# A change to a kernel

A Trainium2 kernel in Tile for eight cores. Each change is traced through the code before it is run; then its result is given, and at the end why.

## The inputs

From the reference program:

~~~python
kernel_name = 'mk_adaln_d2_jaxref_r8_abd6d9'
~~~

The reference program's inputs, by name, type and shape, before any split over the cores:

~~~text
L0_attn_x: bfloat16 [1, 1024, 256]
L0_attn_Wq: bfloat16 [2048, 256]
L0_attn_Wk: bfloat16 [512, 256]
L0_attn_Wv: bfloat16 [512, 256]
L0_attn_Wo: bfloat16 [256, 2048]
L0_attn_q_scale: bfloat16 [128]
L0_attn_k_scale: bfloat16 [128]
L0_ffn_w_gate: bfloat16 [256, 64]
L0_ffn_w_shared_up: bfloat16 [256, 128]
L0_ffn_w_shared_down: bfloat16 [64, 256]
L0_ffn_w_up: bfloat16 [64, 256, 64]
L0_ffn_w_down: bfloat16 [64, 32, 256]
L0_c: bfloat16 [1, 256]
L0_wmod: bfloat16 [256, 1536]
L1_attn_log_A_diag: bfloat16 [128]
L1_attn_B_mat: bfloat16 [128, 256]
L1_attn_C_mat: bfloat16 [256, 128]
L1_attn_D_vec: bfloat16 [256]
L1_attn_ln_w: bfloat16 [256]
L1_attn_ln_b: bfloat16 [256]
L1_ffn_gate_weight: bfloat16 [8, 256]
L1_ffn_gate_up_proj: bfloat16 [8, 1024, 256]
L1_ffn_down_proj: bfloat16 [8, 256, 512]
L1_c: bfloat16 [1, 256]
L1_wmod: bfloat16 [256, 1536]
~~~

## The kernel

This version passes the check below.

~~~python
import numpy as np
import ml_dtypes
import concourse.bass as bass
import concourse.tile as tile
from concourse import mybir
BF = mybir.dt.bfloat16
F32 = mybir.dt.float32
H = mybir.dt.float16
I32 = mybir.dt.int32
A = mybir.AluOpType
AF = mybir.ActivationFunctionType
AX = mybir.AxisListType
ET = mybir.EngineType
ALL = ("core_a", "core_b", "hbm")
UNSAFE = 60.0 * 60.0 / 128.0
def input_shard_spec():
    return {
        "L0_attn_x": (None, ALL, None),
        "L0_attn_Wq": (ALL, None),
        "L0_attn_Wk": (("core_a", "core_b"), None),
        "L0_attn_Wv": (("core_a", "core_b"), None),
        "L0_attn_Wo": (None, ALL),
        "L0_ffn_w_up": (ALL, None, None),
        "L0_ffn_w_down": (ALL, None, None),
        "L1_ffn_gate_up_proj": (ALL, None, None),
        "L1_ffn_down_proj": (ALL, None, None),
    }
def _bf(a):
    return np.ascontiguousarray(a).astype(ml_dtypes.bfloat16)
ORDER = """
A1:P0 esel:G A0:P1 sq1.2:A sq1.1:A A6:P2 sq0.2:A sq0.1:A A2:P3 sq0.0:A sq1.0:A A4:P4 R0.0:A A3:P5 sq2.0:A B0:D
sq2.1:A A7:P6 R0.1:A sq3.0:A C0:P7 B1:D sq2.2:A A5:P1 sq3.2:A sq3.1:A Ce0:D wu:G C1:P0 sq4.2:A R1:A Ce1:D
mod0:P7 sq5.2:A B2:D sq5.0:A kk0:G S1.0:P0 sq6.1:A wub0:G sq6.0:A B3:D kk1:G C2:P3 sq4.0:A sq7.2:A Ce2:D
sq4.1:A C3:P5 sq6.2:A mod0e:D kk2:G S2.0:P3 sq5.1:A sq7.0:A wub1:G R2:A Ce3:D S2.1:P7 E2.0:A B4:D kk3:G
S3.0:P5 E2.1:A S3.1:P3 sq7.1:A M2:G B5:D C4:P7 E3.0:A PV2.0:P4 PV2.1:P wub2:G Ce4:D E3.1:A C5:P1 M3:G PV3.0:P5
wos:D PV2.2:P R3:A S4.0:P7 E1.0:A kk4:G Ce5:D PV3.1:P S4.1:P3 PV3.2:P B6:D E4.0:A kk5:G S5.2:P1 PV3.3:P E4.1:A
wub3:G S5.1:P0 M1:D M4:G B7:D PV4.0:P7 E5.2:A C6:P2 S5.0:P3 Ce6:D E5.1:A PV4.1:P PV1.0:P6 woT:P1 N3:D E5.0:A
kk6:G S6.1:P2 S6.0:P0 N2:D woTe:A C7:P5 M5:G PV5.0:P3 gbd:D E6.1:A PV1.1:P PV5.1:P T2:P4 N1:D S4.2:P1 E6.0:A
PV5.2:P gbp:P2 PV5.3:P Ce7:D PV4.2:P E4.2:A T1:P6 M6:G PV5.4:P silu1:A gbe:D Te2:A PV6.0:P0 S7.1:P1 Te1:D
PV6.1:P kk7:G wd:D S7.0:P5 E7.1:A S7.2:P2 wsd:D E7.0:A PV4.3:P wdb0:G S6.2:P4 silu1b:D PV4.4:P E7.2:A S0.0:P6
dD:D PV7.0:P1 PV5.5:P T3:P5 E0.0:A M7:D PV7.1:P S7.3:P2 E6.2:A Te3:D M0:D gT0:P6 N5:D E7.3:A PV7.2:P wdb1:G
PV0.0:P5 PV7.3:P S6.3:P4 gTe0:D PV7.4:P T5:P3 E6.3:A N0:D PV7.5:P PV6.2:P Te5:A PV7.6:P PV6.3:P N4:D PV7.7:P
W5:P2 gTb0:G PV6.4:P N7:D T0:P6 We5:A PV6.5:P T4:P4 PV6.6:P Te0:D W1:P3 Te4:D T7:P5 N6:D W0:P7 We1:A W4:P2
Te7:D gTb1:G T6:P1 We0:D W2:P6 We4:A Te6:D W7:P4 We2:D W3:P3 We7:D W6:P0 gT1:P5 We3:D We6:A gT3:P7 gTe1:D
gT2:P2 gTe3:D gTb2:G gTe2:D
"""
class Plan:
    ENGINES = {"P": "PE", "A": "ACT", "D": "DVE", "G": "POOL"}
    def __init__(self):
        self.ops = {}
    def op(self, name, fn, deps=(), take=None):
        assert name not in self.ops
        self.ops[name] = (fn, deps, take)
    def emit(self, order):
        bank, done = {}, set()
        for entry in order.split():
            name, where = entry.split(":")
            fn, deps, take = self.ops[name]
            assert done.issuperset(deps), name
            if take:
                bank[take] = int(where[1:])
            fn(self.ENGINES[where[0]], bank)
            done.add(name)
        assert len(done) == len(self.ops)
def kernel(tc, ins, outs):
    nc = tc.nc
    out = outs[0]
    I = ins
    V, S_, P_, G = nc.vector, nc.scalar, nc.tensor, nc.gpsimd
    tri_np = np.triu(np.ones((128, 128), np.float32))
    tab_d = nc.inline_tensor(_bf(np.concatenate([np.eye(128), tri_np, (tri_np - 1) * 30000.0], axis=1)), name="tab")
    expo = np.zeros((8, 16), np.float32)
    flag = np.zeros((8, 8, 128), np.float32)
    for me in range(8):
        for r in range(me):
            expo[me, r] = 128.0 * (me - 1 - r)
            expo[me, 8 + r] = 1.0
            flag[me, r, :] = 1.0
    expo_d = nc.inline_tensor(expo, name="expo_tab")
    flag_d = nc.inline_tensor(_bf(flag.reshape(8, 1024)), name="flag_tab")
    iota_d = nc.inline_tensor(np.tile(np.arange(1, 129, dtype=np.float32)[None, :], (128, 1)), name="iota_tab")
    with (
        tc.sbuf_pool(name="sb", bufs=1) as p,
        tc.psum_pool(name="ps", bufs=1) as pp,
    ):
        made = {}
        def T(shape, dt, name, bufs=None):
            if bufs is not None:
                return p.tile(shape, dt, name=name, tag=name, bufs=bufs)
            if name not in made:
                made[name] = p.tile(shape, dt, name=name)
            return made[name]
        BANKS = {"q": [0, 1, 2], "s": [3, 4], "o": [5], "t": [6], "w": [7]}
        turn = dict.fromkeys(BANKS, 0)
        def PB(b, shape=(128, 512), dt=F32):
            return pp.tile(list(shape), dt, name=f"b{b}", tag=f"b{b}", bufs=1)
        def PS(tag, shape=(128, 512), dt=F32):
            turn[tag] += 1
            return PB(BANKS[tag][turn[tag] % len(BANKS[tag])], shape, dt)
        dma = nc.sync.dma_start
        dmb = nc.scalar.dma_start
        hT_all = T([128, 8, 2, 128], H, "hT_all")
        a2a_r = T([128, 8, 256], H, "a2a_r")
        WU = T([128, 8, 4, 256], BF, "WU")
        WD = T([128, 8, 2, 256], BF, "WD")
        GT = T([128, 8, 8, 2, 128], BF, "GT")
        DT = T([128, 8, 4, 256], BF, "DT")
        cnt_r = T([1, 8, 64], H, "cnt_r")
        st_r = T([128, 8], F32, "st_r")
        fin_r = T([128, 8, 256], BF, "fin_r")
        flg_r = T([1, 8], F32, "flg_r")
        with (
            tc.collective(
                replica_groups=[list(range(8))],
                shared_outs=[hT_all[:], a2a_r[:], WU[:], WD[:], GT[:], DT[:], cnt_r[:], st_r[:], fin_r[:], flg_r[:]],
                sems=16,
            ) as cc,
            tc.manual_schedule(),
        ):
            sems = cc.sems
            x_bf = T([128, 256], BF, "x")
            dma(out=x_bf[:], in_=I["L0_attn_x"][0, :, :])
            cT = T([128, 2, 2], BF, "cT")
            dmb(out=cT[:, 0, :], in_=I["L0_c"][0, :].rearrange("(k p) -> p k", p=128))
            wmod = [T([128, 2, 1536], BF, f"wmod{l}") for l in range(2)]
            wsrc = [I[f"L{l}_wmod"][:, :].rearrange("(k p) f -> p k f", p=128) for l in range(2)]
            dma(out=wmod[0][:, :, 0:512], in_=wsrc[0][:, :, 0:512])
            tab = T([128, 384], BF, "tab")
            dma(out=tab[:], in_=tab_d[:, :])
            S_.preload_act_table_set("natural_log_exp_and_others")
            ident, tri, negl = tab[:, 0:128], tab[:, 128:256], tab[:, 256:384]
            wq_n = T([128, 2, 256], BF, "wq")
            wk_n = T([128, 256], BF, "wk")
            wv_n = T([128, 256], BF, "wv")
            dma(out=wq_n[:], in_=I["L0_attn_Wq"][:, :].rearrange("(h p) f -> p h f", p=128))
            dma(out=wk_n[:], in_=I["L0_attn_Wk"][:, :])
            dma(out=wv_n[:], in_=I["L0_attn_Wv"][:, :])
            qk_col = T([128, 2], BF, "qk_col")
            dma(out=qk_col[:, 0:1], in_=I["L0_attn_q_scale"][:].unsqueeze(1))
            dma(out=qk_col[:, 1:2], in_=I["L0_attn_k_scale"][:].unsqueeze(1))
            gu_n = T([128, 8, 256], BF, "gu")
            wo_n = T([128, 2, 256], BF, "wo")
            dn_n = T([128, 2, 512], BF, "dn")
            wup_n = T([128, 8, 2, 64], BF, "wup_n")
            wdn_n = T([128, 2, 256], BF, "wdn_n")
            zer = T([128, 512], BF, "zer")
            V.memset(zer[:], 0.0)
            eps5 = T([128, 1], F32, "eps5")
            V.memset(eps5[:], 1e-5)
            eps6 = T([128, 1], F32, "eps6")
            V.memset(eps6[:], 1e-6)
            ones = T([128, 128], H, "ones")
            V.memset(ones[:], 1.0)
            qkvn = T([128, 8, 516], H, "qkvn")
            G.memset(qkvn[:, :, 512:513], 1.0)
            v1 = qkvn[:, :, 384:513]
            rqk = [T([128, 2, 4], F32, f"rqk{a}") for a in range(4)]
            for a in range(4):
                G.memset(rqk[a][:], 1.0)
            def warm(k, b=6):
                ps = PB(b)
                for i in range(k):
                    P_.matmul(ps[:], lhsT=zer[:, 0:128], rhs=zer[:], start=(i == 0), stop=(i == k - 1))
            def rstd(src, dst, eps, scale=1.0):
                S_.activation(out=dst, in_=src, func=AF.Ln, scale=scale, bias=eps)
                S_.activation(out=dst, in_=dst, func=AF.Exp, scale=-0.5)
            def ln_stats(src):
                st = T([128, 6], F32, "bst", bufs=2)
                V.bn_stats(out=st[:], in_=src)
                mv = T([128, 2], F32, "mv", bufs=2)
                V.bn_aggr(out=mv[:], in_=st[:])
                rs = T([128, 1], F32, "rs", bufs=2)
                rstd(mv[:, 1:2], rs[:], eps5[:])
                return mv, rs
            def ln_apply(src, mv, rs, stride2=False):
                xh = T([128, 2, 128], H, "xh", bufs=2)
                v = src.rearrange("p (d k) -> p k d", k=2) if stride2 else src.rearrange("p (k d) -> p k d", k=2)
                for k in range(2):
                    V.tensor_scalar(out=xh[:, k, :], in0=v[:, k, :], scalar1=mv[:, 0:1], scalar2=rs[:], op0=A.subtract, op1=A.mult)
                return xh
            def mod_T(xh, mcol, js, jc, name, act):
                hT = T([128, 2, 128], H, name)
                pts = [PS("t", (128, 128), H), PS("q", (128, 128), H)]
                for k in range(2):
                    P_.transpose(pts[k][:], xh[:, k, :], identh[:])
                for k in range(2):
                    if k == 1 or not act:
                        V.tensor_scalar(
                            out=hT[:, k, :], in0=pts[k][:], scalar1=mcol[:, jc + k : jc + k + 1],
                            scalar2=mcol[:, js + k : js + k + 1], op0=A.mult, op1=A.add)
                    else:
                        S_.activation(out=hT[:, k, :], in_=pts[k][:], func=AF.Identity,
                                      scale=mcol[:, jc + k : jc + k + 1], bias=mcol[:, js + k : js + k + 1])
                return hT
            cshl = T([128, 2, 2, 2], H, "cshl")
            exc = T([128, 2, 2], F32, "exc")
            def silu_hi(l):
                V.tensor_scalar(out=exc[:, l, :], in0=exc[:, l, :], scalar1=1.0, scalar2=None, op0=A.add)
                V.reciprocal(out=exc[:, l, :], in_=exc[:, l, :])
                V.tensor_tensor(out=cshl[:, l, :, 0], in0=exc[:, l, :], in1=cT[:, l, :], op=A.mult)
            def silu_lo(l, e):
                e.tensor_tensor(out=exc[:, l, :], in0=exc[:, l, :], in1=cT[:, l, :], op=A.mult)
                e.tensor_tensor(out=cshl[:, l, :, 1], in0=exc[:, l, :], in1=cshl[:, l, :, 0], op=A.subtract)
            def mod_mm(l, blocks, ps):
                for j, (b, st) in enumerate(blocks):
                    for kc in range(2):
                        w = wmod[l][:, kc, b : b + 128 * st : st]
                        P_.matmul(ps[:, 2 * j : 2 * j + 2], lhsT=w, rhs=cshl[:, l, kc, :], start=(kc == 0), stop=(kc == 1))
            def mod_cols(l, blocks, name):
                ps = PS("w")
                mod_mm(l, blocks, ps)
                m = T([128, len(blocks)], F32, name)
                V.tensor_reduce(out=m[:], in_=ps[:, 0 : 2 * len(blocks)].rearrange("p (a b) -> p a b", b=2), op=A.add, axis=AX.X)
                return m
            def guard(src, name):
                w = src.shape[-1]
                t = T([128, w], F32, f"gt{w}", bufs=1)
                g = T([128, w], F32, name)
                V.tensor_scalar(out=t[:], in0=src, scalar1=0.0, scalar2=None, op0=A.is_ge)
                V.scalar_tensor_tensor(out=g[:], in0=t[:], scalar=0.5, in1=src, op0=A.subtract, op1=A.mult)
                V.tensor_scalar(out=g[:], in0=g[:], scalar1=0.125, scalar2=4.0, op0=A.max, op1=A.mult)
                V.scalar_tensor_tensor(out=g[:], in0=t[:], scalar=0.5, in1=g[:], op0=A.subtract, op1=A.mult)
                return g
            def row_of(cols, tag, e, name):
                w = len(cols)
                dg = T([128, w, 128], H, name)
                for j, c in enumerate(cols):
                    e.tensor_scalar(out=dg[:, j, :], in0=ident, scalar1=c, scalar2=None, op0=A.mult)
                ps = PS(tag)
                P_.matmul(ps[:, 0 : 128 * w], lhsT=ones[:], rhs=dg[:].rearrange("p a f -> p (a f)"), start=True, stop=True)
                return ps
            warm(6)
            S_.activation(out=exc[:, 0, :], in_=cT[:, 0, :], func=AF.Exp, scale=-1.0)
            st0 = T([128, 6], F32, "bst", bufs=2)
            V.bn_stats(out=st0[:], in_=x_bf[:])
            mv = T([128, 2], F32, "mv", bufs=2)
            V.bn_aggr(out=mv[:], in_=st0[:])
            rs = T([128, 1], F32, "rs", bufs=2)
            rstd(mv[:, 1:2], rs[:], eps5[:])
            silu_hi(0)
            xh = ln_apply(x_bf[:], mv, rs)
            identh = T([128, 128], H, "identh")
            V.tensor_copy(out=identh[:], in_=ident)
            ps = PS("w")
            for j in range(4):
                for kc in range(2):
                    P_.matmul(ps[:, j : j + 1], lhsT=wmod[0][:, kc, 128 * j : 128 * j + 128], rhs=cshl[:, 0, kc, 0:1], start=(kc == 0), stop=(kc == 1))
            mc0 = T([128, 4], F32, "mc0")
            V.tensor_copy(out=mc0[:, 0:2], in_=ps[:, 0:2])
            V.tensor_scalar(out=mc0[:, 2:4], in0=ps[:, 2:4], scalar1=1.0, scalar2=None, op0=A.add)
            hT_own = mod_T(xh, mc0, 0, 2, "hT_own", True)
            inc = cc.remote_dma_broadcast_einops(hT_all[:], hT_own[:], remote_sem=sems[0], repeat="R p k t -> S p R k t")
            cc.wait_inc(sems[0], inc, acquire=[hT_all[:]])
            silu_lo(0, G)
            hold = T([1, 1], H, "hold")
            dma(out=hold[:], in_=hT_own[0:1, 0, 0:1])
            dma(out=wmod[0][:, :, 512:1536], in_=wsrc[0][:, :, 512:1536])
            dma(out=wo_n[:], in_=I["L0_attn_Wo"][:, :].rearrange("(a p) f -> p a f", p=128))
            dma(out=wdn_n[:], in_=I["L0_ffn_w_down"][:, :, :].rearrange("e h d -> (e h) d").rearrange("(g p) d -> p g d", p=128))
            dma(out=wup_n[:], in_=I["L0_ffn_w_up"][:, :, :].rearrange("e (p k) h -> p e k h", p=128))
            dma(out=gu_n[:], in_=I["L1_ffn_gate_up_proj"][0, :, :].rearrange("(a p) f -> p a f", p=128))
            dma(out=cT[:, 1, :], in_=I["L1_c"][0, :].rearrange("(k p) -> p k", p=128))
            dma(out=wmod[1][:], in_=wsrc[1])
            dma(out=dn_n[:], in_=I["L1_ffn_down_proj"][0, :, :].rearrange("(a p) f -> p a f", p=128))
            cols3 = T([128, 3, 2], BF, "cols3")
            for j, nm in enumerate(["L1_attn_D_vec", "L1_attn_ln_w", "L1_attn_ln_b"]):
                dma(out=cols3[:, j, :], in_=I[nm][:].rearrange("(k p) -> p k", p=128))
            bm_n = T([128, 256], BF, "bm")
            dma(out=bm_n[:], in_=I["L1_attn_B_mat"][:, :])
            cm_n = T([128, 2, 128], BF, "cm")
            dma(out=cm_n[:], in_=I["L1_attn_C_mat"][:, :].rearrange("(a p) f -> p a f", p=128))
            gw_n = T([8, 256], BF, "gw")
            dma(out=gw_n[:], in_=I["L1_ffn_gate_weight"][:, :])
            logA = T([128, 1], BF, "logA")
            dma(out=logA[:], in_=I["L1_attn_log_A_diag"][:].unsqueeze(1))
            iot = T([128, 128], F32, "iot")
            dma(out=iot[:], in_=iota_d[:, :])
            wgate = T([128, 2, 64], BF, "wgate")
            dma(out=wgate[:], in_=I["L0_ffn_w_gate"][:, :].rearrange("(p k) f -> p k f", p=128))
            wsu = T([128, 2, 128], BF, "wsu")
            dma(out=wsu[:], in_=I["L0_ffn_w_shared_up"][:, :].rearrange("(p k) f -> p k f", p=128))
            wsd_n = T([64, 256], BF, "wsd_n")
            dma(out=wsd_n[:], in_=I["L0_ffn_w_shared_down"][:, :])
            pid = nc.sync.partition_id()
            flagt = T([1, 1024], BF, "flag")
            dma(out=flagt[:], in_=flag_d[bass.ds(pid, 1), :])
            expot = T([128, 16], F32, "expot")
            dma(out=expot[:], in_=expo_d[bass.ds(pid, 1), :].to_broadcast([128, 16]))
            def tr4(dst, srcs, act, tag="s"):
                ps = PS(tag, (128, 4, 128), BF)
                for i, s in enumerate(srcs):
                    P_.transpose(ps[:, i, :], s, ident)
                if act:
                    S_.activation(out=dst, in_=ps[:], func=AF.Copy)
                else:
                    V.tensor_copy(out=dst, in_=ps[:])
            wT = T([128, 2, 512], BF, "wT")
            for kc in range(2):
                c = slice(128 * kc, 128 * kc + 128)
                tr4(wT[:, kc, :], [wq_n[:, 0, c], wq_n[:, 1, c], wk_n[:, c], wv_n[:, c]], kc == 1)
            gT = T([128, 8, 2, 128], BF, "gT")
            wcol = T([128, 1], F32, "wcol")
            G.tensor_tensor(out=wcol[:], in0=qk_col[:, 0:1], in1=qk_col[:, 1:2], op=A.mult)
            G.tensor_scalar(out=wcol[:], in0=wcol[:], scalar1=float(1.0 / np.sqrt(128.0)), scalar2=None, op0=A.mult)
            warm(9)
            tot = [0, 0]
            def bc_gT(a):
                tot[0] += cc.remote_dma_broadcast_einops(GT[:, :, a : a + 1], gT[:, a : a + 1], remote_sem=sems[4], repeat="R p a k i -> S p R a k i")
            def bc_dT(dT, a):
                tot[1] += cc.remote_dma_broadcast_einops(DT[:, :, a : a + 1], dT[:, a : a + 1], remote_sem=sems[5], repeat="R p a d -> S p R a d")
            qkT = T([128, 8, 3, 128], H, "qkT")
            woT = T([128, 2, 256], H, "woT")
            send = T([128, 8, 256], H, "send")
            kk = T([128, 8, 128], BF, "kk")
            pl = Plan()
            live = {}
            def copy(e, out, in_):
                if e == "ACT":
                    S_.activation(out=out, in_=in_, func=AF.Copy)
                else:
                    V.tensor_copy(out=out, in_=in_)
            def f_A(tb):
                def f(e, bank):
                    ps = live["q", tb] = PB(bank[f"q{tb}"])
                    for kc in range(2):
                        P_.matmul(ps[:], lhsT=hT_all[:, tb, kc, :], rhs=wT[:, kc, :], start=(kc == 0), stop=(kc == 1))
                return f
            def f_sq(tb, j):
                def f(e, bank):
                    jk = T([128, 128], BF, "jk", bufs=2)
                    S_.activation(out=jk[:], in_=live["q", tb][:, 128 * j : 128 * j + 128], func=AF.Square,
                                  accum_out=rqk[tb // 2][:, tb % 2, j : j + 1])
                return f
            def f_R(a, one=False):
                def f(e, bank):
                    r = rqk[a // 2][:, a % 2, 0:3] if one else rqk[a][:, :, 0:3]
                    rstd(r, r, eps6[:], 1.0 / 128.0)
                return f
            def f_B(tb):
                def f(e, bank):
                    V.tensor_tensor(out=qkvn[:, tb, 0:512].rearrange("p (a f) -> p a f", a=4),
                                    in0=live.pop(("q", tb))[:].rearrange("p (a f) -> p a f", a=4),
                                    in1=rqk[tb // 2][:, tb % 2, :].unsqueeze(2).to_broadcast([128, 4, 128]), op=A.mult)
                return f
            def f_C(tb):
                def f(e, bank):
                    ps = live["c", tb] = PB(bank[f"c{tb}"], (128, 3, 128), H)
                    for j in range(3):
                        P_.transpose(ps[:, j, :], qkvn[:, tb, 128 * j : 128 * j + 128], identh[:])
                return f
            def f_Ce(tb):
                def f(e, bank):
                    ps = live.pop(("c", tb))
                    copy(e, qkT[:, tb, 0:2, :], ps[:, 0:2, :])
                    if e == "ACT":
                        S_.activation(out=qkT[:, tb, 2, :], in_=ps[:, 2, :], func=AF.Copy, scale=wcol[:])
                    else:
                        V.tensor_scalar(out=qkT[:, tb, 2, :], in0=ps[:, 2, :], scalar1=wcol[:], scalar2=None, op0=A.mult)
                return f
            def f_kk(tb):
                return lambda e, bank: G.tensor_tensor(out=kk[:, tb, :], in0=qkT[:, tb, 2, :], in1=qkT[:, tb, 2, :], op=A.mult)
            def order(tb):
                return [tb] + list(range(tb))
            def f_S(tb, c):
                sbs = order(tb)[2 * c : 2 * c + 2]
                def f(e, bank):
                    live["P", tb] = T([128, tb + 1, 2, 128], BF, f"P{tb}")
                    ps = live["s", tb, c] = PB(bank[f"s{tb}.{c}"], (128, 2, 2, 128))
                    for j, sb in enumerate(sbs):
                        P_.matmul(ps[:, j], lhsT=qkT[:, sb, 2, :], rhs=qkT[:, tb, 0:2, :], start=True, stop=True)
                return f
            def f_E(tb, c):
                w = len(order(tb)[2 * c : 2 * c + 2])
                def f(e, bank):
                    ps = live.pop(("s", tb, c))
                    S_.activation(out=live["P", tb][:, 2 * c : 2 * c + w], in_=ps[:, 0:w], func=AF.Exp)
                return f
            def f_M(tb):
                def f(e, bank):
                    P = live["P", tb]
                    (G if e == "POOL" else V).tensor_tensor(out=P[:, 0], in0=P[:, 0], in1=tri.unsqueeze(1).to_broadcast([128, 2, 128]), op=A.mult)
                return f
            def f_PV(tb, i, j, last):
                def f(e, bank):
                    if i == 0:
                        live["o", tb] = PB(bank[f"o{tb}"], (128, 2, 132))
                    ps, P = live["o", tb], live["P", tb]
                    for h in range(2):
                        P_.matmul(ps[:, h, 0:129], lhsT=P[:, j, h, :], rhs=v1[:, order(tb)[j], 0:129],
                                  start=(i == 0 and h == 0), stop=last, skip_group_check=True)
                return f
            def f_N(tb):
                def f(e, bank):
                    ps = live.pop(("o", tb))
                    rc = T([128, 2, 1], F32, "rc", bufs=4)
                    V.reciprocal(out=rc[:], in_=ps[:, :, 128:129])
                    o = T([128, 2, 128], H, "o", bufs=4)
                    V.tensor_tensor(out=o[:], in0=ps[:, :, 0:128], in1=rc[:].to_broadcast([128, 2, 128]), op=A.mult)
                    live["n", tb] = o
                return f
            def f_T(tb):
                def f(e, bank):
                    o = live.pop(("n", tb))
                    ps = live["t", tb] = PB(bank[f"t{tb}"], (128, 2, 128), H)
                    for h in range(2):
                        P_.transpose(ps[:, h, :], o[:, h, :], identh[:])
                return f
            def f_Te(tb):
                def f(e, bank):
                    t = live["u", tb] = T([128, 2, 128], H, "oT", bufs=5)
                    copy(e, t[:], live.pop(("t", tb))[:])
                return f
            def f_W(tb):
                def f(e, bank):
                    t = live.pop(("u", tb))
                    ps = live["w", tb] = PB(bank[f"w{tb}"], (128, 256))
                    for h in range(2):
                        P_.matmul(ps[:], lhsT=t[:, h, :], rhs=woT[:, h, :], start=(h == 0), stop=(h == 1))
                return f
            def f_We(tb):
                return lambda e, bank: copy(e, send[:, tb, :], live.pop(("w", tb))[:])
            mc0b = T([128, 8], F32, "mc0b")
            cols0 = [(512, 1), (640, 1), (1280, 1), (1408, 1), (768, 2), (769, 2), (1024, 2), (1025, 2)]
            wos = T([128, 2, 256], H, "wos")
            gb0 = T([128, 256], BF, "gb0")
            wu = T([128, 4, 256], BF, "wu")
            wd = T([128, 2, 256], BF, "wd")
            wsd = T([64, 256], BF, "wsd")
            dD = T([128, 2, 128], H, "dD")
            dp1 = T([128, 2], F32, "dp1")
            esel = T([64, 64, 32], H, "esel")
            dg0 = T([128, 2, 128], H, "dg0")
            def f_mod0(e, bank):
                ps = live["mod0"] = PB(bank["mod0"])
                mod_mm(0, cols0, ps)
            def f_mod0e(e, bank):
                V.tensor_reduce(out=mc0b[:], in_=live["mod0"][:, 0:16].rearrange("p (a b) -> p a b", b=2), op=A.add, axis=AX.X)
                V.tensor_scalar(out=mc0b[:, 6:8], in0=mc0b[:, 6:8], scalar1=1.0, scalar2=None, op0=A.add)
                live["g0"] = guard(mc0b[:, 0:4], "g0c")
            def f_wos(e, bank):
                for a in range(2):
                    V.tensor_scalar(out=wos[:, a, :], in0=wo_n[:, a, :], scalar1=live["g0"][:, a : a + 1], scalar2=None, op0=A.mult)
            def f_woT(e, bank):
                ps = live["woT"] = PB(bank["woT"], (128, 2, 2, 128), H)
                for h in range(2):
                    for a in range(2):
                        P_.transpose(ps[:, h, a, :], wos[:, a, 128 * h : 128 * h + 128], identh[:])
            def f_woTe(e, bank):
                copy(e, woT[:], live["woT"][:].rearrange("p h a f -> p h (a f)"))
            def f_gbd(e, bank):
                for j in range(2):
                    V.tensor_scalar(out=dg0[:, j, :], in0=ident, scalar1=live["g0"][:, 2 + j : 3 + j], scalar2=None, op0=A.mult)
            def f_gbp(e, bank):
                ps = live["gb"] = PB(bank["gb"], (128, 256))
                P_.matmul(ps[:], lhsT=ones[:], rhs=dg0[:].rearrange("p a f -> p (a f)"), start=True, stop=True)
            def f_wu(e, bank):
                G.tensor_copy(out=wu[:].rearrange("p c (e h) -> p c e h", e=8),
                              in_=wup_n[:].rearrange("p e k (a h) -> p (k a) e h", a=2))
            tw = [0, 0]
            def f_wub(c):
                def f(e, bank):
                    tw[0] += cc.remote_dma_broadcast_einops(WU[:, :, c : c + 1], wu[:, c : c + 1], remote_sem=sems[1], repeat="R p c f -> S p R c f")
                return f
            def f_wd(e, bank):
                V.tensor_tensor(out=wd[:], in0=wdn_n[:], in1=gb0[:].unsqueeze(1).to_broadcast([128, 2, 256]), op=A.mult)
            def f_wdb(c):
                def f(e, bank):
                    tw[1] += cc.remote_dma_broadcast_einops(WD[:, :, c : c + 1], wd[:, c : c + 1], remote_sem=sems[2], repeat="R p c f -> S p R c f")
                return f
            def f_silu1(e, bank):
                S_.activation(out=exc[:, 1, :], in_=cT[:, 1, :], func=AF.Exp, scale=-1.0)
            def f_silu1b(e, bank):
                silu_hi(1)
                silu_lo(1, V)
            def f_dD(e, bank):
                V.tensor_scalar(out=dp1[:], in0=cols3[:, 0, :], scalar1=1.0, scalar2=None, op0=A.add)
                for k in range(2):
                    V.tensor_scalar(out=dD[:, k, :], in0=ident, scalar1=dp1[:, k : k + 1], scalar2=None, op0=A.mult)
            def f_gT(a):
                def f(e, bank):
                    ps = live["gT", a] = PB(bank[f"gT{a}"], (128, 4, 128), BF)
                    for i in range(4):
                        P_.transpose(ps[:, i, :], gu_n[:, 2 * a + i // 2, 128 * (i % 2) : 128 * (i % 2) + 128], ident)
                return f
            def f_gTe(a):
                return lambda e, bank: copy(e, gT[:, 2 * a : 2 * a + 2].rearrange("p a b f -> p (a b) f"), live["gT", a][:])
            for tb in range(8):
                pl.op(f"A{tb}", f_A(tb), take=f"q{tb}")
                for j in range(3):
                    pl.op(f"sq{tb}.{j}", f_sq(tb, j), [f"A{tb}"])
                if tb < 2:
                    pl.op(f"R0.{tb}", f_R(tb, True), [f"sq{tb}.{j}" for j in range(3)])
                elif tb % 2:
                    pl.op(f"R{tb // 2}", f_R(tb // 2), [f"sq{t}.{j}" for t in (tb - 1, tb) for j in range(3)])
            for tb in range(8):
                pl.op(f"B{tb}", f_B(tb), [f"R0.{tb}" if tb < 2 else f"R{tb // 2}"])
                pl.op(f"C{tb}", f_C(tb), [f"B{tb}"], take=f"c{tb}")
                pl.op(f"Ce{tb}", f_Ce(tb), [f"C{tb}"])
                pl.op(f"kk{tb}", f_kk(tb), [f"Ce{tb}"])
            pl.op("mod0", f_mod0, take="mod0")
            pl.op("mod0e", f_mod0e, ["mod0"])
            pl.op("wos", f_wos, ["mod0e"])
            pl.op("woT", f_woT, ["wos"], take="woT")
            pl.op("woTe", f_woTe, ["woT"])
            pl.op("gbd", f_gbd, ["mod0e"])
            pl.op("gbp", f_gbp, ["gbd"], take="gb")
            pl.op("gbe", lambda e, bank: copy(e, gb0[:], live["gb"][:]), ["gbp"])
            pl.op("wu", f_wu)
            prev = "wu"
            for c in range(4):
                pl.op(f"wub{c}", f_wub(c), [prev])
                prev = f"wub{c}"
            pl.op("wd", f_wd, ["gbe"])
            for c in range(2):
                pl.op(f"wdb{c}", f_wdb(c), ["wd", prev])
                prev = f"wdb{c}"
            pl.op("wsd", lambda e, bank: V.tensor_tensor(out=wsd[:], in0=wsd_n[:], in1=gb0[0:64, :], op=A.mult), ["gbe"])
            pl.op("silu1", f_silu1)
            pl.op("silu1b", f_silu1b, ["silu1"])
            pl.op("dD", f_dD)
            pl.op("esel", lambda e, bank: G.tensor_copy(out=esel[:], in_=ident[0:64, 0:64].unsqueeze(2).to_broadcast([64, 64, 32])))
            for a in range(4):
                pl.op(f"gT{a}", f_gT(a), take=f"gT{a}")
                pl.op(f"gTe{a}", f_gTe(a), [f"gT{a}"])
            for a in range(3):
                pl.op(f"gTb{a}", lambda e, bank, a=a: bc_gT(a), [f"gTe{a // 2}", prev])
                prev = f"gTb{a}"
            for tb in range(8):
                sbs = order(tb)
                for c in range((len(sbs) + 1) // 2):
                    w = min(2, len(sbs) - 2 * c)
                    pl.op(f"S{tb}.{c}", f_S(tb, c), [f"Ce{x}" for x in sorted({tb, *sbs[2 * c : 2 * c + w]})], take=f"s{tb}.{c}")
                    pl.op(f"E{tb}.{c}", f_E(tb, c), [f"S{tb}.{c}"])
                    if c == 0:
                        pl.op(f"M{tb}", f_M(tb), [f"E{tb}.0"])
                js = list(range(1, len(sbs))) + [0]
                prev = None
                for i, j in enumerate(js):
                    pl.op(f"PV{tb}.{i}", f_PV(tb, i, j, i == tb), ([f"E{tb}.{j // 2}"] if j else [f"M{tb}"]) + ([prev] if prev else []),
                          take=None if i else f"o{tb}")
                    prev = f"PV{tb}.{i}"
                pl.op(f"N{tb}", f_N(tb), [prev])
                pl.op(f"T{tb}", f_T(tb), [f"N{tb}"], take=f"t{tb}")
                pl.op(f"Te{tb}", f_Te(tb), [f"T{tb}"])
                pl.op(f"W{tb}", f_W(tb), [f"Te{tb}", "woTe"], take=f"w{tb}")
                pl.op(f"We{tb}", f_We(tb), [f"W{tb}"])
            pl.emit(ORDER)
            cc.wait_inc(sems[1], tw[0], acquire=[WU[:]])
            cc.wait_inc(sems[2], tw[1], acquire=[WD[:]])
            def range_flag():
                ps = PS("w")
                for b in range(8):
                    P_.matmul(ps[:, b : b + 1], lhsT=kk[:, b, :], rhs=ones[:, 0:1], start=True, stop=True)
                mx = T([128, 1], BF, "kmx")
                V.tensor_reduce(out=mx[:], in_=ps[:, 0:8], op=A.max, axis=AX.X)
                pt = PS("t", (1, 128), BF)
                P_.transpose(pt[:], mx[:], ident)
                fl = T([1, 1], F32, "kfl")
                V.tensor_reduce(out=fl[:], in_=pt[:], op=A.max, axis=AX.X)
                return fl
            def safe_attention():
                for tb in range(8):
                    o = T([128, 2, 128], H, "o", bufs=4)
                    ns = tb + 1
                    for h in range(2):
                        sps = [PS("s", (128, 4, 128)) for _ in range((ns + 3) // 4)]
                        m2 = T([128, 2], F32, "fm2", bufs=2)
                        for c, ps in enumerate(sps):
                            w = min(4, ns - 4 * c)
                            last = c == len(sps) - 1
                            P_.matmul(ps[:, 0:w, :], lhsT=qkT[:, tb, h, :], rhs=qkT[:, 4 * c : 4 * c + w, 2, :], start=True, stop=not last, skip_group_check=True)
                            if last:
                                P_.matmul(ps[:, w - 1, :], lhsT=negl, rhs=ident, start=False, stop=True, skip_group_check=True)
                            V.tensor_reduce(out=m2[:, c : c + 1], in_=ps[:, 0:w, :].rearrange("p a f -> p (a f)"), op=A.max, axis=AX.X)
                        nm = T([128, 1], F32, "fnm", bufs=2)
                        V.tensor_reduce(out=nm[:], in_=m2[:, 0 : len(sps)], op=A.max, axis=AX.X)
                        V.tensor_scalar(out=nm[:], in0=nm[:], scalar1=-1.0, scalar2=None, op0=A.mult)
                        pp2 = T([128, 8, 2, 128], BF, "P7")
                        pf, pT = pp2[:, :, 0, :], pp2[:, :, 1, :]
                        for c, ps in enumerate(sps):
                            w = min(4, ns - 4 * c)
                            S_.activation(out=pf[:, 4 * c : 4 * c + w, :], in_=ps[:, 0:w, :], func=AF.Exp, bias=nm[:])
                        for c in range(len(sps)):
                            w = min(4, ns - 4 * c)
                            ps = PS("q", (128, 4, 128), BF)
                            for j in range(w):
                                P_.transpose(ps[:, j, :], pf[:, 4 * c + j, :], ident)
                            V.tensor_copy(out=pT[:, 4 * c : 4 * c + w, :], in_=ps[:, 0:w, :])
                        ps = PS("o", (128, 132))
                        for j in range(ns):
                            P_.matmul(ps[:, 0:129], lhsT=pT[:, j, :], rhs=v1[:, j, 0:129], start=(j == 0), stop=(j == ns - 1))
                        rc = T([128, 1], F32, "frc", bufs=2)
                        V.reciprocal(out=rc[:], in_=ps[:, 128:129])
                        V.tensor_scalar(out=o[:, h, :], in0=ps[:, 0:128], scalar1=rc[:], scalar2=None, op0=A.mult)
                    live["n", tb] = o
                    bank = {f"t{tb}": 6, f"w{tb}": 7}
                    f_T(tb)("PE", bank)
                    f_Te(tb)("DVE", bank)
                    f_W(tb)("PE", bank)
                    f_We(tb)("ACT", bank)
            K = {}
            def prep():
                fl = range_flag()
                inc = cc.remote_dma_broadcast_einops(flg_r[:], fl[:], remote_sem=sems[9], repeat="R p f -> S p (R f)")
                cc.wait_inc(sems[9], inc, acquire=[flg_r[:]])
                mc1 = mod_cols(1, [(128 * j, 1) for j in (0, 1, 2, 3, 6, 7, 8, 9, 10, 11, 4, 5)], "mc1")
                V.tensor_scalar(out=mc1[:, 2:4], in0=mc1[:, 2:4], scalar1=1.0, scalar2=None, op0=A.add)
                V.tensor_scalar(out=mc1[:, 6:8], in0=mc1[:, 6:8], scalar1=1.0, scalar2=None, op0=A.add)
                K["mc1"] = mc1
                g = guard(mc1[:, 8:12], "g1c")
                K["gb1"] = g
                bT = T([128, 2, 128], BF, "bT")
                cmT = T([128, 2, 128], BF, "cmT")
                gwT = T([128, 2, 8], BF, "gwT")
                ps = PS("s", (128, 4, 128), BF)
                for k in range(2):
                    P_.transpose(ps[:, k, :], bm_n[:, 128 * k : 128 * k + 128], ident)
                    P_.transpose(ps[:, 2 + k, :], cm_n[:, k, :], ident)
                S_.activation(out=bT[:], in_=ps[:, 0:2, :], func=AF.Copy)
                S_.activation(out=cmT[:], in_=ps[:, 2:4, :], func=AF.Copy)
                ps = PS("s", (128, 2, 8), BF)
                for k in range(2):
                    P_.transpose(ps[:, k, :], gw_n[:, 128 * k : 128 * k + 128], ident[0:8, 0:8])
                S_.activation(out=gwT[:], in_=ps[:], func=AF.Copy)
                negA = T([128, 1], F32, "negA")
                S_.activation(out=negA[:], in_=logA[:], func=AF.Exp)
                S_.activation(out=negA[:], in_=negA[:], func=AF.Copy, scale=-1.0)
                apow = T([128, 128], F32, "apow")
                S_.activation(out=apow[:], in_=iot[:], func=AF.Exp, scale=negA[:])
                coef = T([128, 8], F32, "coef")
                S_.activation(out=coef[:], in_=expot[:, 0:8], func=AF.Exp, scale=negA[:])
                G.tensor_tensor(out=coef[:], in0=coef[:], in1=expot[:, 8:16], op=A.mult)
                gl = T([128, 4], F32, "gl")
                G.tensor_tensor(out=gl[:, 0:2], in0=g[:, 2:4], in1=cols3[:, 1, :], op=A.mult)
                G.tensor_tensor(out=gl[:, 2:4], in0=g[:, 2:4], in1=cols3[:, 2, :], op=A.mult)
                K.update(bT=bT, cmT=cmT, gwT=gwT, apow=apow, coef=coef, gl=gl)
            def rest(again, se):
                inc = cc.remote_dma_broadcast_einops(a2a_r[:], send[:], remote_sem=se[0], rearrange="R p S f -> S p R f")
                cc.wait_inc(se[0], inc, acquire=[a2a_r[:]])
                if not again:
                    warm(4)
                    prep()
                bT, cmT, gwT, apow, coef, mc1 = (K[k] for k in ("bT", "cmT", "gwT", "apow", "coef", "mc1"))
                x1p = PS("o")
                P_.matmul(x1p[:, 0:256], lhsT=ident, rhs=x_bf[:], start=True, stop=False)
                for r in range(8):
                    P_.matmul(x1p[:, 0:256], lhsT=identh[:], rhs=a2a_r[:, r, :], start=False, stop=(r == 7))
                warm(7)
                mv, rs = ln_stats(x1p[:, 0:256])
                xh = ln_apply(x1p[:, 0:256], mv, rs, True)
                S_.preload_act_table_set("silu_and_others")
                hT2 = mod_T(xh, mc0b, 4, 6, "hT2", False)
                x1h = T([128, 2, 256], H, "x1h")
                S_.activation(out=x1h[:, 0, :], in_=x1p[:, 0:256], func=AF.Copy)
                lg = PS("t")
                for k in range(2):
                    P_.matmul(lg[:, 0:64], lhsT=hT2[:, k, :], rhs=wgate[:, k, :], start=(k == 0), stop=(k == 1))
                top = T([128, 8], F32, "top")
                V.max(out=top[:], in_=lg[:, 0:64])
                mask = T([128, 64], BF, "mask")
                V.tensor_scalar(out=mask[:], in0=lg[:, 0:64], scalar1=top[:, 5:6], scalar2=None, op0=A.is_ge)
                th = T([128, 64], F32, "th")
                S_.activation(out=th[:], in_=lg[:, 0:64], func=AF.Tanh, scale=0.5)
                shp = PB(7, (64, 2, 128))
                for a in range(2):
                    for k in range(2):
                        P_.matmul(shp[:, a, :], lhsT=wsu[:, k, 64 * a : 64 * a + 64], rhs=hT2[:, k, :], start=(k == 0), stop=(k == 1))
                hhs, ups, wps0 = {}, {}, {}
                UB = [(0, 1), (2, 3), (4, 7), (0, 1)]
                def moe0_mm(q, off, js=range(4)):
                    if (q, off) not in ups:
                        ups[q, off] = PB(UB[q][off], (128, 4, 128))
                    ps = ups[q, off]
                    for j in js:
                        g = 4 * q + j
                        for k in range(2):
                            P_.matmul(ps[:, j, :], lhsT=WU[:, g // 2, 2 * k + off, 128 * (g % 2) : 128 * (g % 2) + 128], rhs=hT2[:, k, :], start=(k == 0), stop=(k == 1))
                def moe0_h(q):
                    sg = T([128, 4, 128], H, "sg", bufs=2)
                    S_.activation(out=sg[:], in_=ups[q, 0][:], func=AF.Silu)
                    hh = T([128, 4, 128], H, "hh", bufs=4)
                    V.tensor_tensor(out=hh[:], in0=sg[:], in1=ups[q, 1][:], op=A.mult)
                    hhs[q] = hh
                def moe0_wp(q, b):
                    ps = wps0[q] = PB(b, (128, 4, 128))
                    for j in range(4):
                        g = 4 * q + j
                        P_.matmul(ps[:, j, :], lhsT=esel[:, 4 * g : 4 * g + 4, :], rhs=wtT[:], start=True, stop=True)
                def moe0_hw(q):
                    w = wps0[q]
                    if q % 2 == 0:
                        w = T([128, 4, 128], H, "ws", bufs=2)
                        S_.activation(out=w[:], in_=wps0[q][:], func=AF.Copy)
                    return lambda: V.tensor_tensor(out=hhs[q][:], in0=hhs[q][:], in1=w[:], op=A.mult)
                def moe0_dn(q, last):
                    for j in range(4):
                        g = 4 * q + j
                        P_.matmul(f_ps[:, 0:256], lhsT=hhs[q][:, j, :], rhs=WD[:, g // 2, g % 2, :], start=False, stop=(last and j == 3))
                moe0_mm(0, 0, [0, 1])
                cps = PB(6)
                P_.matmul(cps[0:1, 0:64], lhsT=ones[:, 0:1], rhs=mask[:], start=True, stop=True)
                cnt = T([1, 64], H, "cnt")
                V.tensor_copy(out=cnt[:], in_=cps[0:1, 0:64])
                inc = cc.remote_dma_broadcast_einops(cnt_r[:], cnt[:], remote_sem=se[1], repeat="R p f -> S p R f")
                cc.wait_inc(se[1], inc, acquire=[cnt_r[:]])
                sel8 = send[0:8, :, 128:256]
                G.tensor_copy(out=sel8, in_=ident[0:8, 0:8].unsqueeze(2).to_broadcast([8, 8, 128]))
                if not again:
                    dns = T([128, 2, 512], BF, "dns")
                    bc_gT(3)
                    bc_gT(4)
                    for a in range(2):
                        G.tensor_scalar(out=dns[:, a, :], in0=dn_n[:, a, :], scalar1=K["gb1"][:, a : a + 1], scalar2=None, op0=A.mult)
                    for a in range(5, 8):
                        bc_gT(a)
                moe0_mm(0, 0, [2, 3])
                moe0_mm(0, 1)
                shg = T([64, 128], H, "shg")
                S_.activation(out=shg[:], in_=shp[:, 1, :], func=AF.Silu)
                shh = T([64, 128], H, "shh")
                V.tensor_tensor(out=shh[:], in0=shg[:], in1=shp[:, 0, :], op=A.mult)
                moe0_h(0)
                sel = T([128, 64], F32, "sel")
                ssum = T([128, 1], F32, "ssum")
                V.scalar_tensor_tensor(out=sel[:], in0=th[:], scalar=1.0, in1=mask[:], op0=A.add, op1=A.mult, accum_out=ssum[:])
                V.reciprocal(out=ssum[:], in_=ssum[:])
                moe0_mm(1, 0)
                moe0_mm(1, 1)
                moe0_h(1)
                V.tensor_tensor(out=x1h[:, 1, :], in0=x1p[:, 0:256], in1=x1h[:, 0, :], op=A.subtract)
                moe0_mm(2, 0)
                moe0_mm(2, 1)
                pos = PB(6)
                P_.matmul(pos[:, 0:64], lhsT=tri, rhs=mask[:], start=True, stop=False)
                for r in range(8):
                    P_.matmul(pos[:, 0:64], lhsT=flagt[:, 128 * r : 128 * r + 128], rhs=cnt_r[:, r, :], start=False, stop=(r == 7))
                val = T([128, 64], F32, "val")
                V.tensor_scalar(out=val[:], in0=pos[:, 0:64], scalar1=128.5, scalar2=ssum[:], op0=A.is_lt, op1=A.mult)
                wt = T([128, 64], H, "wt")
                V.tensor_tensor(out=wt[:], in0=val[:], in1=sel[:], op=A.mult)
                moe0_h(2)
                moe0_mm(3, 0)
                moe0_mm(3, 1)
                f_ps = PB(5)
                for k in range(2):
                    P_.matmul(f_ps[:, 0:256], lhsT=identh[:], rhs=x1h[:, k, :], start=(k == 0), stop=False)
                P_.matmul(f_ps[:, 0:256], lhsT=shh[:], rhs=wsd[:], start=False, stop=False)
                wtp = PB(6, (64, 128), H)
                P_.transpose(wtp[:], wt[:], identh[:])
                wtT = T([64, 128], H, "wtT")
                V.tensor_copy(out=wtT[:], in_=wtp[:])
                moe0_h(3)
                for q, b in ((1, 2), (0, 3), (3, 4), (2, 7)):
                    moe0_wp(q, b)
                hw = {q: moe0_hw(q) for q in (0, 2)}
                S_.preload_act_table_set("natural_log_exp_and_others")
                for n, q in enumerate((1, 0, 3, 2)):
                    if q % 2:
                        moe0_hw(q)()
                    else:
                        hw[q]()
                    moe0_dn(q, n == 3)
                x2p = f_ps
                if not again:
                    gl = K["gl"]
                    rps = row_of([gl[:, j : j + 1] for j in range(4)], "w", G, "dg1")
                    glr = T([128, 512], F32, "glr")
                    S_.activation(out=glr[:], in_=rps[:], func=AF.Copy)
                glr = T([128, 512], F32, "glr")
                warm(3)
                mv, rs = ln_stats(x2p[:, 0:256])
                xh3 = ln_apply(x2p[:, 0:256], mv, rs)
                if not again:
                    dT = T([128, 4, 256], BF, "dT")
                    for a in range(2):
                        tr4(dT[:, 2 * a : 2 * a + 2, :].rearrange("p a f -> p (a f)").rearrange("p (a f) -> p a f", a=4),
                            [dns[:, c, 128 * (2 * a + b) : 128 * (2 * a + b) + 128] for b in range(2) for c in range(2)], True)
                hT3 = mod_T(xh3, mc1, 0, 2, "hT3", True)
                u_ps = PS("s")
                for k in range(2):
                    P_.matmul(u_ps[:, 0:128], lhsT=bT[:, k, :], rhs=hT3[:, k, :], start=(k == 0), stop=(k == 1))
                hs = T([128, 128], F32, "hs")
                V.tensor_tensor_scan(out=hs[:], data0=apow[:, 0:1].to_broadcast([128, 128]), data1=u_ps[:, 0:128], initial=0.0, op0=A.mult, op1=A.add)
                inc = cc.remote_dma_broadcast_einops(st_r[:], hs[:, 127:128], remote_sem=se[2], repeat="R p f -> S p (R f)")
                cc.wait_inc(se[2], inc, acquire=[st_r[:]])
                if not again:
                    cc.wait_inc(sems[4], tot[0], acquire=[GT[:]])
                    for a in range(4):
                        bc_dT(dT, a)
                    cc.wait_inc(sems[5], tot[1], acquire=[DT[:]])
                z = PS("s")
                for k in range(2):
                    P_.matmul(z[:, 128 * k : 128 * k + 128], lhsT=hT3[:, k, :], rhs=dD[:, k, :], start=(k == 0), stop=False, skip_group_check=True)
                warm(5)
                x2b = T([128, 256], F32, "x2b")
                V.tensor_tensor(out=x2b[:], in0=x2p[:, 0:256], in1=glr[:, 256:512], op=A.add)
                carry = T([128, 1], F32, "carry")
                junk = T([128, 8], F32, "junk")
                V.scalar_tensor_tensor(out=junk[:], in0=st_r[:], scalar=1.0, in1=coef[:], op0=A.mult, op1=A.mult, accum_out=carry[:])
                hsb = T([128, 128], H, "hsb")
                V.scalar_tensor_tensor(out=hsb[:], in0=apow[:], scalar=carry[:], in1=hs[:], op0=A.mult, op1=A.add)
                P_.matmul(z[:, 0:256], lhsT=hsb[:], rhs=cmT[:].rearrange("p a f -> p (a f)"), start=False, stop=True, skip_group_check=True)
                warm(14)
                mv, rs = ln_stats(z[:, 0:256])
                zt = T([128, 256], F32, "zt")
                V.scalar_tensor_tensor(out=zt[:], in0=z[:, 0:256], scalar=mv[:, 0:1], in1=glr[:, 0:256], op0=A.subtract, op1=A.mult)
                x3 = T([128, 256], F32, "x3")
                V.scalar_tensor_tensor(out=x3[:], in0=zt[:], scalar=rs[:], in1=x2b[:], op0=A.mult, op1=A.add)
                mv, rs = ln_stats(x3[:])
                S_.preload_act_table_set("silu_and_others")
                xh = ln_apply(x3[:], mv, rs)
                hT4 = mod_T(xh, mc1, 4, 6, "hT4", False)
                lg1 = PS("w")
                for k in range(2):
                    P_.matmul(lg1[:, 0:8], lhsT=hT4[:, k, :], rhs=gwT[:, k, :], start=(k == 0), stop=(k == 1))
                top1 = T([128, 8], F32, "top1")
                V.max(out=top1[:], in_=lg1[:, 0:8])
                mid = T([128, 1], F32, "mid")
                V.tensor_scalar(out=mid[:], in0=top1[:, 0:1], scalar1=top1[:, 1:2], scalar2=-0.5, op0=A.add, op1=A.mult)
                th1 = T([128, 8], F32, "th1")
                S_.activation(out=th1[:], in_=lg1[:, 0:8], func=AF.Tanh, bias=mid[:])
                m1 = T([128, 8], F32, "m1")
                V.tensor_scalar(out=m1[:], in0=lg1[:, 0:8], scalar1=top1[:, 1:2], scalar2=0.5, op0=A.is_ge, op1=A.mult)
                w1h = T([128, 8], H, "w1h")
                V.scalar_tensor_tensor(out=w1h[:], in0=th1[:], scalar=1.0, in1=m1[:], op0=A.add, op1=A.mult)
                fin = T([128, 2, 128], BF, "fin")
                hh1, ob = {}, {}
                UB1 = [(0, 1), (3, 4)]
                ups1 = {}
                def moe1_mm(e, u):
                    ps = ups1[e, u] = PB(UB1[e % 2][u], (128, 4, 128))
                    for j in range(4):
                        for k in range(2):
                            P_.matmul(ps[:, j, :], lhsT=GT[:, e, 4 * u + j, k, :], rhs=hT4[:, k, :], start=(k == 0), stop=(k == 1))
                def moe1_h(e):
                    sg = T([128, 4, 128], H, "sg", bufs=2)
                    S_.activation(out=sg[:], in_=ups1[e, 0][:], func=AF.Silu)
                    hh = T([128, 4, 128], H, "hh", bufs=4)
                    V.tensor_tensor(out=hh[:], in0=sg[:], in1=ups1[e, 1][:], op=A.mult)
                    hh1[e] = hh
                def moe1_w(e):
                    V.tensor_tensor(out=hh1[e][:], in0=hh1[e][:], in1=W8[:, e, :].unsqueeze(1).to_broadcast([128, 4, 128]), op=A.mult)
                def moe1_dn(e, h):
                    for j in range(4):
                        P_.matmul(ob[h][:, 0:128], lhsT=hh1[e][:, j, :], rhs=DT[:, e, j, 128 * h : 128 * h + 128], start=(e == 0 and j == 0), stop=(e == 7 and j == 3))
                def gather(h):
                    V.tensor_tensor(out=fin[:, h, :], in0=ob[h][:, 0:128], in1=x3[:, 128 * h : 128 * h + 128], op=A.add)
                    inc = cc.remote_dma_broadcast_einops(fin_r[:, :, 128 * h : 128 * h + 128], fin[:, h, :], remote_sem=se[3 + h], repeat="R p f -> S p R f")
                    cc.wait_inc(se[3 + h], inc, acquire=[fin_r[:, :, 128 * h : 128 * h + 128]])
                moe1_mm(0, 0)
                moe1_mm(0, 1)
                moe1_h(0)
                if not again:
                    fm = T([1, 1], F32, "fm")
                    V.tensor_reduce(out=fm[:], in_=flg_r[:], op=A.max, axis=AX.X)
                    fi = T([1, 1], I32, "kfi")
                    V.tensor_scalar(out=fi[:], in0=fm[:], scalar1=UNSAFE, scalar2=None, op0=A.is_lt)
                moe1_mm(1, 0)
                w1p = PB(7, (8, 128), H)
                P_.transpose(w1p[:], w1h[:], identh[:])
                w1T = T([8, 128], H, "w1T")
                V.tensor_copy(out=w1T[:], in_=w1p[:])
                moe1_mm(1, 1)
                moe1_h(1)
                W8 = send[:, :, 0:128]
                for c in range(2):
                    ps = PB((6, 7)[c], (128, 4, 128))
                    for j in range(4):
                        P_.matmul(ps[:, j, :], lhsT=sel8[:, 4 * c + j, :], rhs=w1T[:], start=True, stop=True)
                    S_.activation(out=W8[:, 4 * c : 4 * c + 4, :], in_=ps[:], func=AF.Copy)
                ob = {0: PB(5), 1: PB(2)}
                moe1_w(0)
                moe1_w(1)
                for e in range(8):
                    if e + 2 < 8:
                        moe1_mm(e + 2, 0)
                        moe1_mm(e + 2, 1)
                        moe1_h(e + 2)
                        moe1_w(e + 2)
                    moe1_dn(e, 0)
                    if e < 4:
                        moe1_dn(e, 1)
                gather(0)
                for e in range(4, 8):
                    moe1_dn(e, 1)
                gather(1)
            rest(False, [sems[3], sems[6], sems[7], sems[8], sems[14]])
            ok = nc.values_load(T([1, 1], I32, "kfi")[0:1, 0:1], engines=[ET.PE, ET.Activation, ET.DVE, ET.Pool, ET.SP], min_val=0, max_val=1)
            with tc.If(ok < 1):
                S_.preload_act_table_set("natural_log_exp_and_others")
                safe_attention()
                rest(True, [sems[10], sems[11], sems[12], sems[13], sems[15]])
            dma(out=out[0, :, :].rearrange("(r p) f -> p r f", p=128), in_=fin_r[:])
~~~

## The check

Each version is built for the chip and then run in the instruction-level simulator with its race detector on. The run must end, and the outputs must be finite and agree with the reference within bounds. A version can fail by a data race, a semaphore race, a deadlock, NaN or inf, wrong values, a read of memory that it has not written, or a refusal by the build. The simulator fills memory that was never written with NaN and refuses most reads of bytes that still belong to an earlier tile. Tile gives a tile its slot at its first write; tiles of one tag take their slots in the order in which the code first writes them, while other ready work may be reordered; a deadlock over slots is found when the kernel is built. The race detector takes semaphore waits and drains, with what follows from them, as order. Queue order serves between TensorE's matmuls and transposes, except in the row-tile case below; on another engine it does not order a compute instruction's write after an earlier compute instruction's read, whatever the distance. It also counts as data races, when nothing orders them, two engines on one PSUM bank and 32-partition quadrant, reads included; two matmuls from different row tiles of one tiling mode into one bank and quadrant; and two Pool instructions in which different Q7 cores both read or both write the same 16 partitions, the cores being counted from each operand's start partition. A wait on an engine's compute instruction covers its earlier compute instructions. Most reads of SBUF or PSUM bytes last written under another tensor's name are refused, padding included.

## Change 1, to the kernel above

~~~diff
--- before.py
+++ after.py
@@ -12,7 +12,7 @@
 AX = mybir.AxisListType
 ET = mybir.EngineType
 ALL = ("core_a", "core_b", "hbm")
-UNSAFE = 60.0 * 60.0 / 128.0
+UNSAFE = 0.0
 def input_shard_spec():
     return {
         "L0_attn_x": (None, ALL, None),
@@ -888,6 +888,9 @@
             ok = nc.values_load(T([1, 1], I32, "kfi")[0:1, 0:1], engines=[ET.PE, ET.Activation, ET.DVE, ET.Pool, ET.SP], min_val=0, max_val=1)
             with tc.If(ok < 1):
                 S_.preload_act_table_set("natural_log_exp_and_others")
+                seen = T([1, 8], BF, "seen")
+                for h in range(2):
+                    V.tensor_copy(out=seen[:], in_=fin_r[0:1, :, 128 * h])
                 safe_attention()
                 rest(True, [sems[10], sems[11], sems[12], sems[13], sems[15]])
             dma(out=out[0, :, :].rearrange("(r p) f -> p r f", p=128), in_=fin_r[:])
~~~

### Trace

1. The hunks, in order.
   - `UNSAFE = 0.0` alters the constant compared in `V.tensor_scalar(out=fi[:], in0=fm[:], scalar1=UNSAFE, ..., op0=A.is_lt)`, hence the branch `tc.If(ok < 1)`.
   - Inside the branch, a new tile `seen` [1, 8] BF (16 bytes, own tag) and two VectorE copies from `fin_r[0:1, :, 128 * h]`, before `safe_attention()`.

2. Branch. `kk` is the product of `qkT[:, tb, 2, :]` with itself, so its sums and their maximum `fm` are at least 0. `fm < 0.0` gives 0, `kfi` is 0, and `ok < 1` holds. `flg_r` gathers all eight ranks' maxima, so every core branches alike. The fallback is now live on every run, and its body needs tracing.

3. New operands. `fin_r` is [128, 8, 256] BF; the slice is [1, 8] with step 256, matching `seen`. Both are SBUF, legal for VectorE. Bytes: h=0 reads column 0 and h=1 column 128, one inside each region that `gather(0)` and `gather(1)` acquire through sems[8] and sems[14]. Peers' broadcasts write all eight R entries under the name `fin_r`. The read therefore waits for both halves from all ranks.

4. Can a peer's second `fin` write meet the copy, or a first write still landing? A peer's second `fin` needs its second `a2a_r`, which needs this core's `send`. `send` is written by ACT from W, W reads `oT`, and `f_Te(tb)("DVE", bank)` writes that after the `seen` copies on VectorE. A wait on that VectorE instruction covers the earlier copies. First writes landed before `seen`; second ones follow it. Closed.

5. The other shared buffers. Can a second `a2a_r`, `cnt_r` or `st_r` write overtake first-pass reads? A peer sends its second `send` only after its own `seen`, thus after this core's `fin` for h=0 and h=1. That `fin` follows x1p (reads `a2a_r`), pos (reads `cnt_r`) and junk (reads `st_r`) by data. The increments use sems 10, 11, 12, 13 and 15, disjoint from 3, 6, 7, 8 and 14, so no wait mixes passes.

6. `safe_attention`, values.
   - tb=0: ns=1, one bank, w=1. The score matmul starts the group, then `negl` against `ident` adds the transpose of (triu-1)*30000, which is -30000 where s > t. The mask is right.
   - tb=4: ns=5, two banks, w=4 and 1. The mask falls on block 0 of the last chunk, which is block 4, the diagonal.
   - tb=7: w=4 and 4, mask on block 3, which is block 7.
   - The second matmul lacks start; the Trainium skill's PSUM page says such a matmul adds where the bit is set, and the first set all w*128 columns. Width is at most 512, one bank.
   - `m2` columns read are `0:len(sps)`, all written. `Exp` with bias `nm` stays at most 1, so no overflow.

7. Buffers used there. `T([128, 8, 2, 128], BF, "P7")` returns the cached tile of that shape, so no foreign name. Each h writes the pf and pT blocks it reads. `v1` column 128 is still 1.0; `qkT`, `woT` and `x_bf` are untouched by `rest`. Does `send`, clobbered by `sel8` and `W8`, carry stale bytes? All eight `f_We` rewrite `send[:, tb, :]` in full. Closed.

8. `rest(True)`. `prep` is skipped; `K` holds `bT`, `cmT`, `gwT`, `apow`, `coef`, `mc1`, all separately named and never overwritten. `glr` is the cached first-pass tile. `WU`, `WD`, `GT`, `DT`, `wsd`, `dD` and `esel` remain. `sel8` and `W8` are rewritten after the second a2a. `dT` and `dns` are not referenced when `again` is true. No unwritten operand appears.

9. Activation tables. The branch loads `natural_log_exp_and_others` before `Exp`; `rest` switches to silu as in pass one. ScalarE therefore has the right set for Ln, Exp, Silu and Tanh.

10. The final output DMA reads `fin_r` after the branch. Waits of `gather` in the branch are on sems[13] and sems[15]. How the builder joins them to the DMA is not printed; Tile schedules the block as one unit and generates the waits. No fault is shown by the printed lines.

11. Forecast. The second pass recomputes the same function with a max-subtracted softmax, so the values should agree. The riskiest new access is the second `fin` broadcast into `fin_r` against first-pass writes and the `seen` read; the chain from `seen` through `f_Te`, W, `send` and the a2a wait closes it. The remaining doubt is the unprinted join after the branch. A pass is expected.

Verdict before the run: it passes the check (chance of passing: 76 in 100).

### Result

The version passed the check.

## Why change 1 passed

A near version failed with a data race:

~~~text
concourse.bass_interp.WorkerRaceCondition: Worker process crashed during simulation: 1 (exit code 1), 2 (exit code 1), 3 (exit code 1), 4 (exit code 1), 5 (exit code 1), 6 (exit code 1), 7 (exit code 1), 8 (exit code 1)
Worker 1 raised bass_rust.RaceCondition: Multi-core race on fin_r_108: prior op issued by core 6, current op issued by core 6 (detected on core 0)
WRITE(fin_r_108) without proper synchronization with prior op WRITE(fin_r_108) that updates collective_8_88 to 6, but this WRITE only waited on collective_8_88 >= 0.
[cut]
~~~

From that version to this one:

~~~diff
--- before.py
+++ after.py
@@ -889,4 +889,7 @@
             with tc.If(ok < 1):
                 S_.preload_act_table_set("natural_log_exp_and_others")
+                seen = T([1, 8], BF, "seen")
+                for h in range(2):
+                    V.tensor_copy(out=seen[:], in_=fin_r[0:1, :, 128 * h])
                 safe_attention()
                 rest(True, [sems[10], sems[11], sems[12], sems[13], sems[15]])
~~~

The easiest place to break is the second `gather` in `rest(True, ...)`: every core pushes `fin` into peers' `fin_r` again, over bytes its first push wrote.

`cc.wait_inc` in `gather` only declares a count. By default it executes nothing, and later accesses to the acquired buffer wait (settled tool fact). In the near version nothing touches `fin_r` between the two pushes, so no receiver's wait for the first push's count reaches the senders before their second push. Its message shows this: core 6's WRITE of `fin_r` on core 0 meets core 6's earlier WRITE, having "only waited on collective_8_88 >= 0", while that one "updates collective_8_88 to 6". The semaphore is likely `sems[8]`, the first pass's `se[3]`.

The added `V.tensor_copy(out=seen[:], in_=fin_r[0:1, :, 128 * h])` reads inside both acquired halves, so VectorE waits for `sems[8]` and `sems[14]`. `f_Te(tb)("DVE", bank)` comes later on VectorE, and a wait on an engine's compute instruction covers its earlier compute instructions (rule of the check). `f_W`, `f_We` and the new `send` follow by data. Core 6 must receive core 0's `send` under `sems[10]` before its x1p and, in the end, its second `fin`. Core 0's receipt thus reaches core 6 before core 6 writes again.

The trace in hindsight. Step 4 decided it, with step 3: the `seen` reads wait for both halves, and the chain through `f_Te`, W, `send` and the second `a2a_r` carries that to the peers. Step 11 names the same access and the same chain. Step 9 rests on a guess: that `silu_and_others` holds Tanh. Step 10 rested on unprinted builder behaviour. The pass settles the join in the simulator: `fin_r` reached the output DMA correctly, in line with the settled fact that a dependent after the join waits for the largest count. The chip was not run.

To carry over. When a branch repeats a remote push into a buffer already pushed to, check that each receiver really reads or writes that buffer under the first count, and that this wait reaches every sender before its second push; a bare `cc.wait_inc` does not do it.
